# A change to a kernel

A Trainium2 kernel in raw Bass. Each change is traced through the code before it is run; then its result is given, and at the end why.

## The inputs

From the reference program:

~~~python
kernel_name = 'mk_decoder_preln_d1_seqx_r4_e2fa70'
~~~

The reference program's inputs, by name, type and shape:

~~~text
x: float32 [32, 128, 512]
ctx_512: float32 [32, 128, 128]
L0_attn_Wr: float32 [512, 512]
L0_attn_br: float32 [512]
L0_attn_Wk: float32 [512, 512]
L0_attn_bk: float32 [512]
L0_attn_Wv: float32 [512, 512]
L0_attn_bv: float32 [512]
L0_attn_Wg: float32 [512, 512]
L0_attn_bg: float32 [512]
L0_attn_Wo: float32 [512, 512]
L0_attn_bo: float32 [512]
L0_attn_ln_g: float32 [512]
L0_attn_ln_b: float32 [512]
L0_attn_maa_k: float32 [512]
L0_attn_maa_v: float32 [512]
L0_attn_maa_r: float32 [512]
L0_attn_maa_g: float32 [512]
L0_attn_time_decay: float32 [32]
L0_attn_time_faaaa: float32 [32]
L0_ffn_ln_w: float32 [512]
L0_ffn_ln_b: float32 [512]
L0_ffn_W1: float32 [2048, 512]
L0_ffn_b1: float32 [2048]
L0_ffn_W2: float32 [512, 2048]
L0_ffn_b2: float32 [512]
~~~

## The kernel

This version passes the check below. Parts that the changes do not touch are left out, as marked.

~~~python
from contextlib import ExitStack
import numpy as np
import concourse.bass as bass
from concourse import mybir
F32 = mybir.dt.float32
BF16 = mybir.dt.bfloat16
I16 = mybir.dt.int16
U16 = mybir.dt.uint16
I8 = mybir.dt.int8
ALU = mybir.AluOpType
ACT = mybir.ActivationFunctionType
AX_X = mybir.AxisListType.X
P = 128
NSEQ = 32
T = 128
C = 512
KT = C // P
H = 32
D = C // H
NKV = 8
GQ = H // NKV
# ... lines 22 to 27 stand in the diff
BLK = 32
EPS = 1e-5
# ... lines 30 to 35 left out
UNSCALE = 2.0 ** -10
TABLE_EXP = "natural_log_exp_and_others"
TABLE_GELU = "gelu_apprx_tanh_and_others"
R_WEIGHTS = ("Wv", "Wk", "Wr", "Wg", "Wo")
COLUMNS = ("bv", "bk", "br", "bg", "ln_g", "ln_b", "maa_v", "maa_k", "maa_r", "maa_g")
ROWS = ("bo", "ffn_ln_w", "ffn_ln_b", "b2")
def build(nc, x, ctx_in, weights, w12, columns, rows, heads, b1, masks_in, out):
    with ExitStack() as ctx:
        def sb(name, shape, dtype=F32):
            return ctx.enter_context(nc.sbuf_tensor(name, shape, dtype))
        named = {}
        def sem(name):
            if name not in named:
                named[name] = ctx.enter_context(nc.semaphore(name))
            return named[name]
        rt = ctx.enter_context(nc.psum_tensor("rt", [P, 4 * 512], F32))
        bank_a, bank_b, bank_o, bank_y = (ctx.enter_context(nc.psum_tensor(f"bank_{k}", [P, 512], F32)) for k in "aboy")
        def rtb(g):
            return rt[:, g * 512:(g + 1) * 512]
        wt = {k: sb(f"w_{k}", [P, KT, C]) for k in R_WEIGHTS}
        w1q = sb("w1q", [P, FT, KT, P], BF16)
        w2q = sb("w2q", [P, FT, C], BF16)
        masks = sb("masks", [P, 3 * P + 6 * HALF + 2])
        ident, headmean, centre = (masks[:, i * P:(i + 1) * P] for i in range(3))
        minus_dist, on_diagonal = (masks[:, 3 * P + i * 3 * HALF:3 * P + (i + 1) * 3 * HALF] for i in range(2))
        parity = masks[:, 3 * P + 6 * HALF:]
# ... lines 62 to 72 left out
        b1row = sb("b1row", [P, FF])
        xin = [sb(f"xin{i}", [P, C]) for i in range(3)]
# ... lines 75 to 78 left out
        shift = {k: sb(f"shift_{k}", [P, 2]) for k in "qxf"}
        xT = sb("xT", [P, KT, T + 1])
# ... lines 81 to 86 stand in the diff
        rT = sb("rT", [P, KT, T])
        rz = sb("rz", [P, KT, 4, HALF])
        att = sb("att", [P, 4, 2, 3, HALF])
        yT = sb("yT", [P, KT, T])
        gh = sb("gh", [P, KT, T])
        gt = sb("gt", [P, KT, T])
        x1 = [sb(f"x1_{i}", [P, C]) for i in range(2)]
        context = [sb(f"context{i}", [P, 3, 2 * P]) for i in range(2)]
        kv = [t[:, 0, :].rearrange("p (h c) -> p h c", c=2 * D) for t in context]
        kx, kd = ([t[:, k, :].rearrange("p (i t) -> p i t", i=2) for t in context] for k in (1, 2))
        xq = sb("xq", [P, GQ, NKV * D])
# ... lines 98 to 101 left out
        pT = sb("pT", [P, 4, GQ * T])
        oT = sb("oT", [P, GQ, T])
        odense = sb("odense", [P, GQ, T])
        oden = sb("oden", [P, T])
        rden = sb("rden", [P, H])
        x2 = [sb(f"x2_{i}", [P, C]) for i in range(3)]
        a_bf = [sb(f"a{i}", [P, C], BF16) for i in range(2)]
        hw = sb("hw", [P, C])
        hz = sb("hz", [P, 2 * C], BF16)
        h_bf = hz[:, 0:C]
        zo = sb("zo", [P, 2 * C], BF16)
        z_bf, o_bf = [hz[:, C:2 * C], zo[:, 0:C]], zo[:, C:2 * C]
        hqT = sb("hqT", [P, KT, T], BF16)
# ... lines 115 to 120 stand in the diff
        sizes = (("h", 16), ("g0", 32), ("g1", 32))
        amax = {k: sb(f"amax_{k}", [P, n]) for k, n in sizes}
        unit, pow2 = ({k: sb(f"{name}_{k}", [P, n, 2], BF16) for k, n in sizes} for name in ("unit", "pow2"))
        wv_rows = pT[:, :, :].rearrange("p g n -> p (g n)")
# ... lines 125 to 132 left out
        def in_pairs(ap):
            return ap.rearrange("p (b k two) -> p b k two", k=BLK // 2, two=2)
        def pair_per_block(ap, nb):
            return ap[:, :, :].unsqueeze(2).to_broadcast([P, nb, BLK // 2, 2])
        def heads4(ap):
            return ap.rearrange("p (h t) -> p h t", h=4)
# ... lines 139 to 150 left out
        def _(e):
# ... lines 152 to 155 left out
            def load(name):
                dst, src = once[name]
# ... lines 158 to 195 left out
                    e.wait_ge(sem("pe_dT"), n)
                e.dma_start(oden[D * i:D * i + D, :], src[D:P:32, :, :].rearrange("g j t -> g (j t)")).then_inc(sem(f"sp_oden{i}"), 16)
            def even_sums(n):
                e.wait_ge(sem("act_oT0"), n + 1)
                sums_gathered(n, 0, odense)
            def odd_outputs(n):
                e.wait_ge(sem("act_oT1"), n + 1)
                sums_gathered(n, 1, oT)
                e.wait_ge(sem("sp_oden0"), 16 * (n + 1))
                for g in range(4):
                    e.dma_start(odense[32 * g + D:32 * g + 32, :, :], oT[32 * g:32 * g + D, :, :]).then_inc(sem("sp_odense"), 16)
# ... lines 207 to 211 left out
            def w12_turned(n):
                e.wait_ge(sem("dve_w_q"), n + 1)
                k, half = n // 2 % 4, n % 2
                if n < 8:
                    dst = w1q[:, 4 * k + 2 * half:4 * k + 2 * half + 2, :, :].rearrange("p m k n -> p (m k) n")
                else:
                    dst = w2q[:, 8 * half:8 * half + 8, k * P:(k + 1) * P]
                e.dma_start(dst, wq[n % 2], transpose=True).then_inc(sem(f"sp_wT{n % 2}"), 16)
            def hidden_turned(n):
                e.wait_ge(sem("dve_hq"), n + 1)
                if n:
                    for j in range(4):
                        e.wait_ge(sem(f"pe_z{j}"), n)
                e.dma_start(hqT[:, :, :], h_bf, transpose=True).then_inc(sem("sp_hqT"), 16)
            def gelu_turned(n, i):
                e.wait_ge(sem(f"dve_gq{i}"), n + 1)
                if n:
                    e.wait_ge(sem(f"pe_down{i}"), n)
# ... lines 230 to 236 stand in the diff
                    e.wait_ge(sem(f"sp_out{i}"), 16 * len(range(i, NSEQ, 3)))
# ... lines 238 to 245 left out
            load("Wk")
# ... lines 247 to 613 left out
            hidden_turned(29)
            gelu_turned(28, 0)
            even_sums(30)
            gelu_turned(28, 1)
            odd_outputs(30)
            queries_spread(31)
            maxima_to_rows(31)
# ... lines 621 to 635 stand in the diff
        @block.tensor
        def _(e):
            def turn_x(n):
                e.wait_ge(sem("act_xn"), n + 1)
                for c in range(KT):
                    done = e.transpose(bank_o[:, c * P:(c + 1) * P], xn[:, c * P:(c + 1) * P], ident[:, :])
                done.then_inc(sem("pe_xT"), 1)
            def centre_values():
                e.wait_ge(sem("sp_Wv"), 16)
                e.wait_ge(sem("sp_masks"), 16)
                e.wait_ge(sem("sp_columns"), 16)
                for f in range(KT):
                    for c in range(KT):
                        at = f * C + c * P
# ... lines 650 to 670 left out
            def scores_r(n, i):
# ... lines 672 to 676 left out
                for mm in range(2):
                    m = 2 * i + mm
                    for side, keys, q0, q1 in pieces:
                        for g in range(4):
                            rows32 = slice(32 * g, 32 * g + 32)
                            at = (3 * mm + q0 % 3) * HALF
# ... lines 683 to 686 left out
            def values_r(n, i):
# ... lines 688 to 692 left out
                for mm in range(2):
# ... lines 694 to 697 left out
                    for a in range(2):
                        for g in range(4):
                            at = a * H * D + 2 * D * (4 * m + g)
# ... lines 701 to 706 left out
                    e.wait_ge(sem("sp_masks"), 16)
# ... lines 708 to 730 left out
            def turn_maxima(n):
                e.wait_ge(sem("dve_mx0"), n + 1)
                e.wait_ge(sem("dve_mx1"), n + 1)
                e.transpose(bank_o[:, 0:P], negm[:, :], ident[:, :]).then_inc(sem("pe_mT"), 1)
            def scores_x(n, i):
                e.wait_ge(sem("sp_neg"), 16 * (n + 1))
                for g in range(4):
                    rows32 = slice(32 * g, 32 * g + 32)
                    done = e.matmul(rtb(g), kx[n % 2][rows32, i, :], qx[rows32, i, :, :], start=True, stop=True)
# ... lines 740 to 747 stand in the diff
                for i in range(2):
                    e.wait_ge(sem(f"sp_oden{i}"), 16 * (n + 1))
                e.transpose(bank_o[:, 0:P], oden[:, :], ident[:, :]).then_inc(sem("pe_dT"), 1)
            def turn_out(n):
                e.wait_ge(sem("sp_odense"), 64 * (n + 1))
# ... lines 753 to 760 stand in the diff
                for c in range(KT):
                    done = e.matmul(bank[:, :], hqT[:, c, :], w1q[:, 4 * j:4 * j + 4, c, :],
# ... lines 763 to 773 stand in the diff
                e.wait_ge(sem("pool_zeros"), 1)
# ... lines 775 to 830 left out
            e.wait_ge(sem("act_oT0"), 1)
            values_x(0, 1)
            scores_r(2, 0)
            e.wait_ge(sem("act_oT1"), 1)
# ... lines 835 to 841 left out
            e.wait_ge(sem("dve_rd"), 1)
# ... lines 843 to 851 left out
            e.wait_ge(sem("dve_nm"), 1)
# ... lines 853 to 868 left out
            e.wait_ge(sem("act_oT0"), 2)
# ... lines 870 to 874 left out
            e.wait_ge(sem("act_oT1"), 2)
# ... lines 876 to 878 left out
            e.wait_ge(sem("dve_ze1"), 1)
            up(0, 3, bank_b)
            scores_max(2, 1)
            e.wait_ge(sem("dve_rd"), 2)
            turn_x(4)
            e.wait_ge(sem("dve_ze0"), 1)
# ... lines 885 to 891 left out
            e.wait_ge(sem("dve_ze3"), 1)
# ... lines 893 to 895 left out
            e.wait_ge(sem("dve_nm"), 2)
            turn_maxima(2)
            e.wait_ge(sem("dve_ze2"), 1)
# ... lines 899 to 918 left out
            e.wait_ge(sem("act_oT0"), 3)
# ... lines 920 to 926 left out
            e.wait_ge(sem("dve_ze1"), 2)
            up(1, 3, bank_b)
            e.wait_ge(sem("act_oT1"), 3)
            turn_sums(2)
            scores_max(3, 1)
            e.wait_ge(sem("dve_ze0"), 2)
# ... lines 933 to 935 left out
            e.wait_ge(sem("dve_rd"), 3)
# ... lines 937 to 941 left out
            e.wait_ge(sem("dve_ze3"), 2)
# ... lines 943 to 945 left out
            e.wait_ge(sem("dve_nm"), 3)
            turn_maxima(3)
            e.wait_ge(sem("dve_ze2"), 2)
# ... lines 949 to 963 left out
            e.wait_ge(sem("act_ex1"), 4)
            scores_r(5, 0)
            e.wait_ge(sem("act_oT0"), 4)
# ... lines 967 to 969 left out
            e.wait_ge(sem("act_oT1"), 4)
# ... lines 971 to 976 left out
            e.wait_ge(sem("dve_ze0"), 3)
# ... lines 978 to 980 left out
            e.wait_ge(sem("dve_ze1"), 3)
# ... lines 982 to 984 left out
            e.wait_ge(sem("dve_rd"), 4)
            turn_out(3)
            e.wait_ge(sem("dve_ze3"), 3)
# ... lines 988 to 990 left out
            e.wait_ge(sem("dve_ze2"), 3)
# ... lines 992 to 994 left out
            e.wait_ge(sem("dve_nm"), 4)
# ... lines 996 to 1013 left out
            e.wait_ge(sem("act_ex1"), 5)
            scores_r(6, 0)
            e.wait_ge(sem("act_oT0"), 5)
            values_x(4, 1)
            up(3, 1, bank_b)
            e.wait_ge(sem("act_oT1"), 5)
# ... lines 1020 to 1027 left out
            e.wait_ge(sem("dve_ze1"), 4)
# ... lines 1029 to 1032 left out
            e.wait_ge(sem("dve_ze0"), 4)
            up(3, 2, bank_a)
            e.wait_ge(sem("dve_rd"), 5)
            turn_out(4)
            e.wait_ge(sem("dve_ze3"), 4)
# ... lines 1038 to 1040 left out
            e.wait_ge(sem("dve_ze2"), 4)
# ... lines 1042 to 1044 left out
            e.wait_ge(sem("dve_nm"), 5)
# ... lines 1046 to 1067 left out
            e.wait_ge(sem("act_oT0"), 6)
            values_x(5, 1)
            scores_r(7, 0)
            e.wait_ge(sem("dve_ze1"), 5)
            up(4, 3, bank_b)
            e.wait_ge(sem("act_oT1"), 6)
# ... lines 1074 to 1078 left out
            e.wait_ge(sem("dve_ze0"), 5)
# ... lines 1080 to 1084 left out
            e.wait_ge(sem("dve_rd"), 6)
            turn_out(5)
            e.wait_ge(sem("dve_ze3"), 5)
# ... lines 1088 to 1090 left out
            e.wait_ge(sem("dve_ze2"), 5)
# ... lines 1092 to 1094 left out
            e.wait_ge(sem("dve_nm"), 6)
# ... lines 1096 to 1117 left out
            e.wait_ge(sem("act_oT0"), 7)
# ... lines 1119 to 1123 left out
            e.wait_ge(sem("dve_ze1"), 6)
# ... lines 1125 to 1127 left out
            e.wait_ge(sem("dve_ze0"), 6)
            up(5, 2, bank_a)
            e.wait_ge(sem("act_oT1"), 7)
            turn_x(9)
            scores_max(7, 1)
            e.wait_ge(sem("dve_ze3"), 6)
# ... lines 1134 to 1138 left out
            e.wait_ge(sem("dve_rd"), 7)
            turn_out(6)
            e.wait_ge(sem("dve_ze2"), 6)
# ... lines 1142 to 1144 left out
            e.wait_ge(sem("dve_nm"), 7)
# ... lines 1146 to 1167 left out
            e.wait_ge(sem("act_oT0"), 8)
            values_x(7, 1)
            scores_r(9, 0)
            e.wait_ge(sem("dve_ze0"), 7)
# ... lines 1172 to 1175 left out
            e.wait_ge(sem("act_oT1"), 8)
# ... lines 1177 to 1179 left out
            e.wait_ge(sem("dve_ze1"), 7)
            up(6, 3, bank_b)
            e.wait_ge(sem("dve_rd"), 8)
# ... lines 1183 to 1186 left out
            e.wait_ge(sem("dve_ze3"), 7)
# ... lines 1188 to 1190 left out
            e.wait_ge(sem("dve_ze2"), 7)
# ... lines 1192 to 1194 left out
            e.wait_ge(sem("dve_nm"), 8)
# ... lines 1196 to 1217 left out
            e.wait_ge(sem("act_ex1"), 9)
            scores_r(10, 0)
            e.wait_ge(sem("act_oT0"), 9)
# ... lines 1221 to 1224 left out
            e.wait_ge(sem("dve_ze0"), 8)
# ... lines 1226 to 1228 left out
            e.wait_ge(sem("act_oT1"), 9)
            turn_sums(8)
            e.wait_ge(sem("dve_ze1"), 8)
            up(7, 3, bank_b)
            e.wait_ge(sem("dve_rd"), 9)
# ... lines 1234 to 1237 left out
            e.wait_ge(sem("dve_ze3"), 8)
# ... lines 1239 to 1241 left out
            e.wait_ge(sem("dve_ze2"), 8)
# ... lines 1243 to 1245 left out
            e.wait_ge(sem("dve_nm"), 9)
# ... lines 1247 to 1267 left out
            e.wait_ge(sem("dve_ze1"), 9)
            up(8, 3, bank_b)
            e.wait_ge(sem("act_oT0"), 10)
# ... lines 1271 to 1275 left out
            e.wait_ge(sem("act_oT1"), 10)
# ... lines 1277 to 1279 left out
            e.wait_ge(sem("dve_ze0"), 9)
            up(8, 2, bank_a)
            e.wait_ge(sem("dve_rd"), 10)
# ... lines 1283 to 1286 left out
            e.wait_ge(sem("dve_ze3"), 9)
# ... lines 1288 to 1290 left out
            e.wait_ge(sem("dve_ze2"), 9)
# ... lines 1292 to 1294 left out
            e.wait_ge(sem("dve_nm"), 10)
# ... lines 1296 to 1316 left out
            e.wait_ge(sem("act_oT0"), 11)
            values_x(10, 1)
            scores_r(12, 0)
            e.wait_ge(sem("dve_ze1"), 10)
# ... lines 1321 to 1323 left out
            e.wait_ge(sem("dve_ze0"), 10)
            up(9, 2, bank_a)
            e.wait_ge(sem("act_oT1"), 11)
# ... lines 1327 to 1329 left out
            e.wait_ge(sem("dve_rd"), 11)
# ... lines 1331 to 1335 left out
            e.wait_ge(sem("dve_ze3"), 10)
# ... lines 1337 to 1339 left out
            e.wait_ge(sem("dve_ze2"), 10)
# ... lines 1341 to 1343 left out
            e.wait_ge(sem("dve_nm"), 11)
# ... lines 1345 to 1365 left out
            e.wait_ge(sem("act_oT0"), 12)
# ... lines 1367 to 1370 left out
            e.wait_ge(sem("dve_ze1"), 11)
# ... lines 1372 to 1374 left out
                e.wait_ge(sem("act_oT1"), n - 2)
# ... lines 1376 to 1378 left out
                e.wait_ge(sem("dve_ze0"), n - 3)
                up(n - 4, 2, bank_a)
                e.wait_ge(sem("dve_rd"), n - 2)
# ... lines 1382 to 1385 left out
                e.wait_ge(sem("dve_ze3"), n - 3)
# ... lines 1387 to 1389 left out
                e.wait_ge(sem("dve_ze2"), n - 3)
# ... lines 1391 to 1393 left out
                e.wait_ge(sem("dve_nm"), n - 2)
# ... lines 1395 to 1415 left out
                e.wait_ge(sem("act_oT0"), n - 1)
                values_x(n - 2, 1)
                scores_r(n, 0)
                e.wait_ge(sem("dve_ze1"), n - 2)
# ... lines 1420 to 1422 left out
            e.wait_ge(sem("act_oT1"), 24)
# ... lines 1424 to 1429 left out
            e.wait_ge(sem("dve_ze0"), 23)
            up(22, 2, bank_a)
            scores_max(24, 1)
            e.wait_ge(sem("dve_rd"), 24)
            turn_out(23)
            e.wait_ge(sem("dve_ze3"), 23)
# ... lines 1436 to 1438 left out
            e.wait_ge(sem("dve_ze2"), 23)
# ... lines 1440 to 1442 left out
            e.wait_ge(sem("dve_nm"), 24)
# ... lines 1444 to 1464 left out
            e.wait_ge(sem("act_ex1"), 25)
            scores_r(26, 0)
            e.wait_ge(sem("act_oT0"), 25)
            values_x(24, 1)
            e.wait_ge(sem("dve_ze1"), 24)
# ... lines 1470 to 1475 left out
            e.wait_ge(sem("dve_ze0"), 24)
            up(23, 2, bank_a)
            e.wait_ge(sem("act_oT1"), 25)
            turn_sums(24)
            scores_max(25, 1)
            e.wait_ge(sem("dve_rd"), 25)
            turn_x(27)
            e.wait_ge(sem("dve_ze3"), 24)
# ... lines 1484 to 1492 left out
            e.wait_ge(sem("dve_nm"), 25)
            turn_maxima(25)
            e.wait_ge(sem("dve_ze2"), 24)
# ... lines 1496 to 1509 left out
            e.wait_ge(sem("act_oT0"), 26)
# ... lines 1511 to 1519 left out
            e.wait_ge(sem("act_oT1"), 26)
            turn_sums(25)
            scores_max(26, 1)
            e.wait_ge(sem("dve_ze1"), 25)
            up(24, 3, bank_b)
            e.wait_ge(sem("dve_ze0"), 25)
# ... lines 1526 to 1531 left out
            e.wait_ge(sem("dve_rd"), 26)
            turn_x(28)
            e.wait_ge(sem("dve_ze3"), 25)
# ... lines 1535 to 1539 left out
            e.wait_ge(sem("dve_nm"), 26)
# ... lines 1541 to 1764 left out
            e.wait_ge(sem("dve_ze1"), 30)
            up(29, 3, bank_b)
            e.wait_ge(sem("dve_rd"), 31)
            turn_maxima(31)
            e.wait_ge(sem("act_neg"), 32)
            turn_out(30)
            scores_x(31, 0)
            e.wait_ge(sem("dve_nm"), 31)
# ... lines 1773 to 1776 left out
            e.wait_ge(sem("act_oT0"), 32)
            values_x(31, 1)
            down(29, 1)
# ... lines 1780 to 1807 stand in the diff
            def norm_stats(name, src):
                e.bn_stats(stats[name][:, :], src).then_inc(sem(f"dve_mv_{name}"), 1)
            def norm_mv(name, n):
# ... lines 1811 to 1815 left out
                if name != "g":
                    e.wait_ge(sem(f"dve_mv_{name}"), 3 * n + 2)
                    e.tensor_scalar(shift[name][:, 0:1], mv[name][:, 0:1], -1.0, None,
                                    ALU.mult).then_inc(sem(f"dve_mv_{name}"), 1)
# ... lines 1820 to 1822 left out
            def stats_x(n):
# ... lines 1824 to 1830 stand in the diff
                norm_stats("g", a_bf[n % 2][:, :])
# ... lines 1832 to 1834 left out
            def mixed(n, name):
# ... lines 1836 to 1838 left out
                for c in range(KT):
                    done = e.scalar_tensor_tensor(mix[name][:, c, :], xx[:, c, :], col[f"maa_{name}"][:, c:c + 1],
                                                  xT[:, c, 1:T + 1], ALU.mult, ALU.add)
# ... lines 1842 to 1871 left out
            def gated_y(n):
                e.wait_ge(sem("dve_yz"), n + 1)
                e.tensor_tensor(yT[:, :, :], yT[:, :, :], gh[:, :, :], ALU.add).then_inc(sem("dve_yT"), 1)
            def first_sum(n):
                e.wait_ge(sem("pe_out"), n + 1)
                e.wait_ge(sem("pool_xb"), n + 1)
                if n >= 2:
                    e.wait_ge(sem("pool_x2"), n - 1)
                e.tensor_tensor(x1[n % 2][:, :], bank_y[:, :], xin[n % 3][:, :], ALU.add).then_inc(sem("dve_x1"), 1)
            def maxima(n, i):
# ... lines 1882 to 1884 left out
                e.tensor_reduce(negm[:, 0:H].rearrange("p (g a j) -> p g j a", g=4, a=2)[:, :, 2 * i:2 * i + 2, :],
                                rt[:, :].rearrange("p (g j a s) -> p g j a s", g=4, j=2, a=2), AX_X, ALU.max,
                                negate=True).then_inc(sem(f"dve_mx{i}"), 1)
            def denominators(n):
# ... lines 1889 to 1905 stand in the diff
                    e.wait_ge(sem("sp_rows"), 16 * 4)
                    e.wait_ge(sem("sp_wT1"), turned(15))
                e.scalar_tensor_tensor(hw[:, :], a_bf[n % 2][:, :], mv["g"][:, 0:1], row["ffn_ln_w"][:, :],
                                       ALU.subtract, ALU.mult).then_inc(sem("dve_hchain"), 1)
            def hidden(n):
                e.wait_ge(sem("dve_hchain"), 5 * n + 1)
                e.wait_ge(sem("act_rs_g"), 2 * n + 2)
                if n:
                    e.wait_ge(sem("sp_hqT"), 16 * n)
                else:
                    e.wait_ge(sem("sp_wT0"), turned(14))
                e.scalar_tensor_tensor(h_bf, hw[:, :], rstd["g"][:, 0:1], row["ffn_ln_b"][:, :],
                                       ALU.mult, ALU.add).then_inc(sem("dve_hchain"), 1)
            def block_max(key, src, after, n, name):
                e.wait_ge(sem(after), n)
                e.tensor_reduce(amax[key][:, :], blocks(src), AX_X, ALU.max,
                                apply_absolute_value=True).then_inc(sem(name), 1)
# ... lines 1923 to 1932 left out
            def hidden_max(n):
                block_max("h", h_bf, "dve_hchain", 5 * n + 2, "dve_hchain")
# ... lines 1935 to 1937 left out
            def hidden_scale(n):
                e.wait_ge(sem("dve_hchain"), 5 * n + 5)
                e.tensor_tensor(in_pairs(h_bf.bitcast(I16)), in_pairs(h_bf), pair_per_block(unit["h"], 16),
                                ALU.mult).then_inc(sem("dve_hint"), 1)
            def hidden_quantised(n):
                e.wait_ge(sem("dve_hint"), n + 1)
                e.scalar_tensor_tensor(blocks(h_bf), blocks(h_bf.bitcast(I16)), MOST, per_block(pow2["h"], 16),
# ... lines 1945 to 1973 stand in the diff
                    e.wait_ge(sem("dve_res"), n)
                    e.wait_ge(sem("pool_y"), n)
                e.scalar_tensor_tensor(o_bf, bank_y[:, :], UNSCALE, row["b2"][:, :], ALU.mult,
                                       ALU.add).then_inc(sem("dve_o"), 1)
            def residual(n):
                e.wait_ge(sem("dve_o"), n + 1)
# ... lines 1980 to 1985 stand in the diff
                e.tensor_reduce(amax[key][:, :], blocks(wst[n % 2]), AX_X, ALU.max,
# ... lines 1987 to 1989 left out
            def w12_quantise(n):
# ... lines 1991 to 1993 left out
                e.tensor_tensor(in_pairs(wq[n % 2]), in_pairs(w_int[n % 2]), pair_per_block(pow2[f"g{n % 2}"], 32),
                                ALU.mult).then_inc(sem("dve_w_q"), 1)
            def distances(i):
                e.wait_ge(sem("dve_rate"), 1)
                e.wait_ge(sem("sp_masks"), 16)
                e.tensor_tensor(squares_of(wm[:, i, :, :, :, :]), by_kind(minus_dist), by_head(rate, i), ALU.mult).then_inc(sem(f"dve_distance{i}"), 1)
            def bonus_added(i):
                e.wait_ge(sem(f"act_wm{i}"), 1)
                e.wait_ge(sem("pool_diagonal"), i + 1)
                half = wm[:, i, :, :, :, :].rearrange("p g m k t -> p (g m k t)")
# ... lines 2004 to 3385 left out
            second_out(29)
            residual(29)
            up_out(30, 0, bank_a)
            denominators(31)
# ... lines 3390 to 3395 stand in the diff
            up_out(30, 3, bank_b)
# ... lines 3397 to 3405 left out
            gelu_max(30, 1)
# ... lines 3407 to 3430 stand in the diff
                per = 2 if name == "g" else 3
                e.wait_ge(sem(f"dve_mv_{name}"), per * n + 2)
# ... lines 3433 to 3436 left out
            def rstd_exp(name, n):
                per = 2 if name == "g" else 3
                e.wait_ge(sem(f"act_rs_{name}"), per * n + 1)
                e.activation(rstd[name][:, :], logv[name][:, :], ACT.Exp, scale=-0.5).then_inc(sem(f"act_rs_{name}"), 1)
# ... lines 3441 to 3513 left out
            def head_rstd(n):
                e.wait_ge(sem("act_expv"), 2 * n + 1)
                e.activation(yT[:, :, :], yT[:, :, :], ACT.Exp, scale=-0.5).then_inc(sem("act_expv"), 1)
            def queries_x(n):
# ... lines 3518 to 3522 left out
                e.activation(qdense[:, :, :], heads4(rtb(0)), ACT.Copy).then_inc(sem("act_qdense"), 1)
            def maxima_turned(n):
                e.wait_ge(sem("pe_mT"), n + 1)
                if n:
                    e.wait_ge(sem("sp_neg"), 16 * n)
# ... lines 3528 to 3538 stand in the diff
                if n:
                    e.wait_ge(sem("pe_ot"), n)
                    e.wait_ge(sem("sp_oden0"), 16 * n)
                    e.wait_ge(sem("sp_odense"), 64 * n)
                e.activation(odense[:, :, :], heads4(bank_o[:, :]), ACT.Copy).then_inc(sem("act_oT0"), 1)
            def out_odd(n):
# ... lines 3545 to 3548 left out
                e.activation(oT[:, :, :], heads4(bank_o[:, :]), ACT.Copy).then_inc(sem("act_oT1"), 1)
            def values_copied(n):
# ... lines 3551 to 3554 left out
                e.activation(vp[0:HALF, :, :], vz[0:HALF, 0:H * D].rearrange("p (q c) -> p q c", q=PAIRS),
# ... lines 3556 to 3566 stand in the diff
                e.activation(half, half, ACT.Exp).then_inc(sem(f"act_wm{i}"), 1)
            def w12_rounded(n):
# ... lines 3569 to 3573 left out
                e.activation(w_int[n % 2].bitcast(I8)[:, 1::2], wst[n % 2], ACT.Copy).then_inc(sem("act_w_int"), 1)
            def centred():
                e.wait_ge(sem("pe_centred"), 1)
                e.activation(wt["Wv"][:, :, :].rearrange("p k n -> p (k n)"), rt[:, :], ACT.Copy).then_inc(sem("act_Wv"), 1)
                e.activation(bv_row[:, :], bank_y[:, :], ACT.Copy).then_inc(sem("act_Wv"), 1)
            def rate_exp():
                e.wait_ge(sem("sp_heads"), 16)
                e.activation(rate[:, :], rate[:, :], ACT.Exp).then_inc(sem("act_rate"), 1)
# ... lines 3582 to 4739 left out
            rstd_log("g", 31)
            rstd_exp("g", 31)
# ... lines 4742 to 4751 stand in the diff
                e.wait_ge(sem("dve_xx"), n + 1)
                if n:
                    e.wait_ge(sem(f"pe_{name}"), n)
                for c in range(KT):
                    done = e.tensor_scalar(mix[name][:, c, :], xx[:, c, :], col[f"maa_{name}"][:, c:c + 1], 1.0,
                                           ALU.mult, ALU.mult)
                done.then_inc(sem(f"pool_part{name}"), 1)
                e.wait_ge(sem(f"pool_part{name}"), n + 1)
                e.tensor_tensor(mix[name][:, :, :], mix[name][:, :, :], xT[:, :, 1:T + 1],
                                ALU.add).then_inc(sem(f"pool_mix{name}"), 1)
            def by_parity(n):
# ... lines 4763 to 4766 left out
                else:
                    e.wait_ge(sem("sp_masks"), 16)
# ... lines 4769 to 4771 left out
                e.tensor_scalar(rz[:, :, 3, :], rT[:, :, 0:HALF], parity[:, 1:2], 1.0, ALU.mult,
                                ALU.mult).then_inc(sem("pool_rz"), 1)
            def with_bias(n):
# ... lines 4775 to 4778 left out
                e.tensor_tensor(xin[n % 3][:, :], xin[n % 3][:, :], row["bo"][:, :], ALU.add).then_inc(sem("pool_xb"), 1)
            def gate_parts(n):
                e.wait_ge(sem("dve_gate"), n + 1)
                e.tensor_tensor(gh[:, :, :], gt[:, :, :], per_col(half_ln[:, 1, :]), ALU.mult).then_inc(sem("pool_G2"), 1)
                e.wait_ge(sem("pool_G2"), n + 1)
                e.tensor_tensor(gt[:, :, :], gt[:, :, :], per_col(half_ln[:, 0, :]), ALU.mult).then_inc(sem("pool_G1"), 1)
            def gate_rstd(n):
                e.wait_ge(sem("act_expv"), 2 * n + 2)
                e.wait_ge(sem("pool_G1"), n + 1)
                e.tensor_tensor(gt[:, :, :], gt[:, :, :], yT[:, :, :], ALU.mult).then_inc(sem("pool_rsG"), 1)
            def second_sum(n):
# ... lines 4790 to 4796 stand in the diff
            def last_sum(n):
                e.wait_ge(sem("dve_res"), n + 1)
                e.tensor_tensor(x2[n % 3][:, :], x2[n % 3][:, :], o_bf, ALU.add).then_inc(sem("pool_y"), 1)
            def w12_scaled(n):
                w = blocks(wst[n % 2])
                e.wait_ge(sem("dve_w_pow2"), n + 1)
                e.tensor_tensor(w, w, per_block(unit[f"g{n % 2}"], 32), ALU.mult).then_inc(sem("pool_w_scale"), 1)
# ... lines 4804 to 4807 left out
            def bonuses(i):
                if i:
                    e.wait_ge(sem("dve_wm"), 1)
                else:
# ... lines 4812 to 4817 stand in the diff
                e.memset(qx[:, :, :, :], 0.0)
                e.memset(negm[:, H:], 0.0)
                e.memset(oden[:, :], 0.0)
                e.memset(eps[:, :], EPS)
                e.memset(eps_head[:, :], EPS_HEAD).then_inc(sem("pool_zeros"), 1)
# ... lines 4823 to 4828 stand in the diff
            w12_scaled(1)
# ... lines 4830 to 5145 left out
            last_sum(26)
            last_sum(27)
            second_sum(29)
# ... lines 5149 to 5152 left out
            gelu_scale(29, 0)
            last_sum(28)
# ... lines 5155 to 5167 stand in the diff
    distance = np.where(s < t, s + 1 - t, -NEVER)
    kinds = [np.concatenate([distance[:HALF, :HALF]] * 2)] + [distance[:, HALF:]] * 2
    diagonals = [np.concatenate([np.eye(HALF)] * 2)] + [np.eye(P)[:, HALF:]] * 2
    return np.concatenate([
        np.eye(P),
        (head[:, None] == head[None, :]) / D,
        np.eye(P) - (head[:, None] == head[None, :]) / D,
# ... lines 5175 to 5214 left out
~~~

## The check

Each version is built for the chip and then run in the instruction-level simulator with its race detector on. The run must end, and the outputs must be finite and agree with the reference within bounds. A version can fail by a data race, a semaphore race, a deadlock, NaN or inf, wrong values, a read of memory that it has not written, or a refusal by the build. The simulator fills memory that was never written with NaN and refuses most reads of bytes that still belong to an earlier tile. The race detector takes semaphore waits and drains, with what follows from them, as order. Queue order serves between TensorE's matmuls and transposes, except in the row-tile case below; on another engine it does not order a compute instruction's write after an earlier compute instruction's read, whatever the distance. It also counts as data races, when nothing orders them, two engines on one PSUM bank and 32-partition quadrant, reads included; two matmuls from different row tiles of one tiling mode into one bank and quadrant; and two Pool instructions in which different Q7 cores both read or both write the same 16 partitions, the cores being counted from each operand's start partition. A wait on an engine's compute instruction covers its earlier compute instructions. Most reads of SBUF or PSUM bytes last written under another tensor's name are refused, padding included.

## Change 1, to the kernel above

~~~diff
--- before.py
+++ after.py
@@ -22,6 +22,7 @@
 FF = 4 * C
 FT = FF // P
 HALF = T // 2
+LAST = NSEQ - 1
 PAIRS = H // 2
 ODD = H * D + D
 PIECES = 16
@@ -81,6 +82,8 @@
         xx = sb("xx", [P, KT, T])
         xn = xx[:, :, :].rearrange("p k t -> p (k t)")
         mix = {k: sb(f"mix_{k}", [P, KT, T]) for k in "vkrg"}
+        place = sb("place", [P, D + P])
+        ident_bf = sb("ident_bf", [P, P], BF16)
         vz = sb("vz", [P, ODD + H * D + D])
         vp = sb("vp", [P, PAIRS, 2 * D])
         kT = sb("kT", [P, KT, T])
@@ -115,6 +118,15 @@
         gmem = sb("gmem", [P, FF])
         g_bf = gmem[:, 0:FF // 2].bitcast(BF16)
         gqT = gmem[:, FF // 2:FF].bitcast(BF16).rearrange("p (t n) -> p t n", t=FT)
+        last_g, last_gT = (wt["Wk"][:, 2 * i:2 * i + 2, :].bitcast(BF16) for i in range(2))
+        last_g = last_g.rearrange("p k n -> p (k n)")
+        last_gT = last_gT.rearrange("p k (t n) -> p (k t) n", n=P)
+        last_z = wt["Wg"][:, 0:2, :].bitcast(BF16).rearrange("p k n -> p (k n)")
+        last_pT = wt["Wr"]
+        def z_of(n, j):
+            return last_z[:, j * C:(j + 1) * C] if n == LAST else z_bf[j % 2]
+        def g_half(n, i):
+            return (last_g if n == LAST else g_bf)[:, 2 * C * i:2 * C * (i + 1)]
         wst = [gmem[:, i * (FF // 2):(i + 1) * (FF // 2)] for i in range(2)]
         w_int = [t[:, :].bitcast(I16) for t in (x2[2], zo)]
         wq = [hz[:, :], hw[:, :].bitcast(BF16)]
@@ -230,7 +242,10 @@
                 e.dma_start(gqT[:, 8 * i:8 * i + 8, :], g_bf[:, 2 * C * i:2 * C * (i + 1)],
                             transpose=True).then_inc(sem(f"sp_gqT{i}"), 16)
             def store(n):
-                e.wait_ge(sem("pool_y"), n + 1)
+                if n == LAST:
+                    e.wait_ge(sem("dve_res"), n + 2)
+                else:
+                    e.wait_ge(sem("pool_y"), n + 1)
                 e.dma_start(out[n], x2[n % 3][:, :]).then_inc(sem(f"sp_out{n % 3}"), 16)
             def outputs_landed():
                 for i in range(3):
@@ -621,15 +636,10 @@
             gelu_turned(29, 0)
             gelu_turned(29, 1)
             store(28)
-            even_sums(31)
             hidden_turned(30)
-            odd_outputs(31)
             store(29)
-            hidden_turned(31)
             gelu_turned(30, 0)
             gelu_turned(30, 1)
-            gelu_turned(31, 0)
-            gelu_turned(31, 1)
             store(30)
             store(31)
             outputs_landed()
@@ -740,8 +750,9 @@
                 done.then_inc(sem(f"pe_Xt{i}"), 1)
             def values_x(n, i):
                 e.wait_ge(sem(f"act_ex{i}"), n + 1)
+                src = last_pT if (n, i) == (LAST, 1) else pT
                 for g in range(4):
-                    done = e.matmul(bank_o[32 * g:32 * g + 32, :], kv[n % 2][:, 2 * g + i, :], pT[:, g, :],
+                    done = e.matmul(bank_o[32 * g:32 * g + 32, :], kv[n % 2][:, 2 * g + i, :], src[:, g, :],
                                     start=True, stop=True)
                 done.then_inc(sem(f"pe_Xo{i}"), 1)
             def turn_sums(n):
@@ -753,8 +764,41 @@
                 for j in range(GQ):
                     done = e.transpose(bank_o[:, j * P:(j + 1) * P], odense[:, j, :], ident[:, :])
                 done.then_inc(sem("pe_ot"), 1)
+            def last_even(n):
+                e.wait_ge(sem("act_oT0"), n + 1)
+                e.wait_ge(sem("pool_place"), 1)
+                for j in range(GQ):
+                    e.matmul(rtb(j)[:, 0:P], odense[:, j, :], place[:, D:D + P], start=True, stop=False)
+            def last_odd(n):
+                e.wait_ge(sem("act_oT1"), n + 1)
+                for i, src in enumerate((odense, oT)):
+                    for j in range(GQ):
+                        at = 4 * (GQ * i + j)
+                        done = e.matmul(bank_o[:, at:at + 4], src[:, j, :], ident[:, D:P:32], start=True, stop=True)
+                done.then_inc(sem("pe_dT"), 1)
+                for j in range(GQ):
+                    done = e.matmul(rtb(j)[:, 0:P], oT[:, j, :], place[:, 0:P], start=False, stop=True)
+                done.then_inc(sem("pe_ot"), 1)
+            def turn_hidden(n):
+                e.wait_ge(sem("dve_hq"), n + 1)
+                e.wait_ge(sem("pool_place"), 1)
+                for c in range(KT):
+                    done = e.matmul(bank_a[:, c * T:(c + 1) * T], h_bf[:, c * P:(c + 1) * P], ident_bf[:, :],
+                                    start=True, stop=True)
+                done.then_inc(sem("pe_turned"), 1)
+            def turn_gelu(n, i):
+                e.wait_ge(sem(f"dve_gq{i}"), n + 1)
+                for k, bank in enumerate((bank_a, bank_b)):
+                    for c in range(KT):
+                        at = 2 * C * i + C * k + P * c
+                        done = e.matmul(bank[:, c * T:(c + 1) * T], last_g[:, at:at + P], ident_bf[:, :],
+                                        start=True, stop=True)
+                done.then_inc(sem("pe_turned"), 1)
             def up(n, j, bank):
-                e.wait_ge(sem("sp_hqT"), 16 * (n + 1))
+                if n == LAST:
+                    e.wait_ge(sem("act_turned"), 1)
+                else:
+                    e.wait_ge(sem("sp_hqT"), 16 * (n + 1))
                 if n == 0:
                     for k in (2 * j, 2 * j + 1):
                         e.wait_ge(sem(f"sp_wT{k % 2}"), turned(k))
@@ -763,11 +807,16 @@
                                     start=(c == 0), stop=(c == KT - 1))
                 done.then_inc(sem(f"pe_z{j}"), 1)
             def down(n, i):
-                e.wait_ge(sem(f"sp_gqT{i}"), 16 * (n + 1))
+                if n == LAST:
+                    e.wait_ge(sem("act_turned"), i + 2)
+                    e.wait_ge(sem("dve_turned"), i + 1)
+                else:
+                    e.wait_ge(sem(f"sp_gqT{i}"), 16 * (n + 1))
+                turned_g = last_gT if n == LAST else gqT
                 if n == 0:
                     e.wait_ge(sem(f"sp_wT{i}"), turned(14 + i))
                 for t in range(8 * i, 8 * i + 8):
-                    done = e.matmul(bank_y[:, :], gqT[:, t, :], w2q[:, t, :], start=(t == 0), stop=(t == FT - 1))
+                    done = e.matmul(bank_y[:, :], turned_g[:, t, :], w2q[:, t, :], start=(t == 0), stop=(t == FT - 1))
                 done.then_inc(sem(f"pe_down{i}"), 1)
             def start_pe():
                 e.wait_ge(sem("sp_masks"), 16)
@@ -1780,28 +1829,34 @@
             e.wait_ge(sem("dve_ze2"), 30)
             up(30, 0, bank_a)
             e.wait_ge(sem("act_oT1"), 32)
-            turn_sums(31)
+            e.wait_ge(sem("act_ex1"), 32)
+            last_even(31)
+            last_odd(31)
             e.wait_ge(sem("dve_ze3"), 30)
             up(30, 1, bank_b)
-            e.wait_ge(sem("dve_rd"), 32)
-            turn_out(31)
             e.wait_ge(sem("dve_ze0"), 31)
             up(30, 2, bank_a)
             e.wait_ge(sem("dve_ze1"), 31)
             up(30, 3, bank_b)
-            e.wait_ge(sem("dve_ze3"), 31)
-            up(31, 1, bank_b)
-            e.wait_ge(sem("dve_ze2"), 31)
-            up(31, 0, bank_a)
-            e.wait_ge(sem("dve_ze1"), 32)
-            up(31, 3, bank_b)
-            e.wait_ge(sem("dve_ze0"), 32)
-            up(31, 2, bank_a)
             e.wait_ge(sem("dve_o"), 30)
             down(30, 0)
             down(30, 1)
+            e.wait_ge(sem("dve_ze0"), 31)
+            e.wait_ge(sem("dve_ze2"), 31)
+            turn_hidden(31)
+            e.wait_ge(sem("dve_nm"), 32)
+            up(31, 0, rtb(0))
+            up(31, 1, rtb(1))
+            up(31, 2, rtb(2))
+            up(31, 3, rtb(3))
+            e.wait_ge(sem("act_turned"), 1)
+            e.wait_ge(sem("dve_ze3"), 31)
+            turn_gelu(31, 0)
             e.wait_ge(sem("dve_o"), 31)
             down(31, 0)
+            e.wait_ge(sem("act_turned"), 2)
+            e.wait_ge(sem("dve_turned"), 1)
+            turn_gelu(31, 1)
             down(31, 1)
         @block.vector
         def _(e):
@@ -1824,7 +1879,10 @@
                 e.wait_ge(sem("dve_x1"), n + 1)
                 norm_stats("x", x1[n % 2][:, :])
             def stats_f(n):
-                e.wait_ge(sem("pool_x2"), n + 1)
+                if n == LAST:
+                    e.wait_ge(sem("dve_nm"), n + 2)
+                else:
+                    e.wait_ge(sem("pool_x2"), n + 1)
                 norm_stats("f", x2[n % 3][:, :])
             def stats_g(n):
                 e.wait_ge(sem("act_a"), n + 1)
@@ -1889,17 +1947,28 @@
                 e.wait_ge(sem("pe_dT"), n + 1)
                 if n:
                     e.wait_ge(sem("dve_nm"), n)
+                if n == LAST:
+                    sums = bank_o[:, 0:H].rearrange("p (i j g) -> p i g j", i=2, j=GQ)
+                else:
+                    sums = bank_o[:, 0:H].rearrange("p (i g j) -> p i g j", g=4, i=2)
                 e.reciprocal(rden[:, :].rearrange("p (g i j) -> p i g j", g=4, i=2),
-                             bank_o[:, 0:H].rearrange("p (i g j) -> p i g j", g=4, i=2)).then_inc(sem("dve_rd"), 1)
+                             sums).then_inc(sem("dve_rd"), 1)
             def normalise_o(n):
                 e.wait_ge(sem("dve_rd"), n + 1)
                 e.wait_ge(sem("pe_ot"), n + 1)
                 if n >= 3:
                     e.wait_ge(sem(f"sp_out{n % 3}"), 16 * (n // 3))
+                if n == LAST:
+                    outputs = rt[:, :].rearrange("p (j c) -> p j c", j=GQ)[:, :, 0:P].rearrange("p j (h d) -> p h j d", d=D)
+                else:
+                    outputs = bank_o[:, :].rearrange("p (j h d) -> p h j d", j=GQ, d=D)
                 e.tensor_tensor(x2[n % 3][:, :].rearrange("p (h j d) -> p h j d", h=NKV, d=D),
-                                bank_o[:, :].rearrange("p (j h d) -> p h j d", j=GQ, d=D),
+                                outputs,
                                 rden[:, :].rearrange("p (h j) -> p h j", j=GQ).unsqueeze(3).to_broadcast([P, NKV, GQ, D]),
                                 ALU.mult).then_inc(sem("dve_nm"), 1)
+            def second_sum(n):
+                e.wait_ge(sem("dve_nm"), n + 1)
+                e.tensor_tensor(x2[n % 3][:, :], x2[n % 3][:, :], x1[n % 2][:, :], ALU.add).then_inc(sem("dve_nm"), 1)
             def weighted(n):
                 e.wait_ge(sem("dve_mv_g"), 2 * n + 2)
                 if n == 0:
@@ -1945,29 +2014,43 @@
                                        ALU.min, ALU.mult).then_inc(sem("dve_hq"), 1)
             def up_out(n, j, bank):
                 e.wait_ge(sem(f"pe_z{j}"), n + 1)
-                if j >= 2:
+                if n == LAST:
+                    pass
+                elif j >= 2:
                     e.wait_ge(sem(f"act_ge{j - 2}"), n + 1)
                 elif n:
                     e.wait_ge(sem(f"act_ge{j + 2}"), n)
                 else:
                     e.wait_ge(sem("sp_b1"), 16)
-                e.scalar_tensor_tensor(z_bf[j % 2], bank[:, :], UNSCALE, b1row[:, j * C:(j + 1) * C], ALU.mult,
+                e.scalar_tensor_tensor(z_of(n, j), bank[:, :], UNSCALE, b1row[:, j * C:(j + 1) * C], ALU.mult,
                                        ALU.add).then_inc(sem(f"dve_ze{j}"), 1)
             def gelu_max(n, i):
                 e.wait_ge(sem(f"act_ge{2 * i}"), n + 1)
-                block_max(f"g{i}", g_bf[:, 2 * C * i:2 * C * (i + 1)], f"act_ge{2 * i + 1}", n + 1, f"dve_gchain{i}")
+                block_max(f"g{i}", g_half(n, i), f"act_ge{2 * i + 1}", n + 1, f"dve_gchain{i}")
             def gelu_pow2(n, i):
                 block_floor(f"g{i}", f"dve_gchain{i}", 4 * n + 1)
                 block_pow2(f"g{i}", 32, f"dve_gchain{i}", 4 * n + 2).then_inc(sem(f"dve_gchain{i}"), 1)
+            def gelu_scale(n, i):
+                half = g_half(n, i)
+                e.wait_ge(sem(f"dve_gchain{i}"), 4 * n + 3)
+                e.tensor_tensor(in_pairs(half), in_pairs(half), pair_per_block(unit[f"g{i}"], 32),
+                                ALU.mult).then_inc(sem("dve_gchain1"), 1)
             def gelu_round(n, i):
-                half = g_bf[:, 2 * C * i:2 * C * (i + 1)]
-                e.wait_ge(sem(f"pool_gsc{i}"), n + 1)
+                half = g_half(n, i)
+                if n == LAST and i == 1:
+                    e.wait_ge(sem("dve_gchain1"), 4 * n + 4)
+                else:
+                    e.wait_ge(sem(f"pool_gsc{i}"), n + 1)
                 e.tensor_scalar(half.bitcast(I16), half, MOST, None, ALU.min).then_inc(sem(f"dve_gchain{i}"), 1)
             def gelu_quantised(n, i):
-                half = g_bf[:, 2 * C * i:2 * C * (i + 1)]
-                e.wait_ge(sem(f"dve_gchain{i}"), 4 * n + 4)
+                half = g_half(n, i)
+                e.wait_ge(sem(f"dve_gchain{i}"), 4 * n + (5 if (n, i) == (LAST, 1) else 4))
                 e.tensor_tensor(in_pairs(half), in_pairs(half.bitcast(I16)), pair_per_block(pow2[f"g{i}"], 32),
                                 ALU.mult).then_inc(sem(f"dve_gq{i}"), 1)
+            def gelu_copied(n, i):
+                e.wait_ge(sem("pe_turned"), i + 2)
+                e.tensor_scalar(last_gT[:, 8 * i + 4:8 * i + 8, :], heads4(bank_b[:, :]), 1.0, None,
+                                ALU.mult).then_inc(sem("dve_turned"), 1)
             def second_out(n):
                 e.wait_ge(sem("pe_down1"), n + 1)
                 if n:
@@ -1980,6 +2063,9 @@
                 if n:
                     e.wait_ge(sem("pool_y"), n)
                 e.tensor_tensor(o_bf, a_bf[n % 2][:, :], o_bf, ALU.add).then_inc(sem("dve_res"), 1)
+            def last_sum(n):
+                e.wait_ge(sem("dve_res"), n + 1)
+                e.tensor_tensor(x2[n % 3][:, :], x2[n % 3][:, :], o_bf, ALU.add).then_inc(sem("dve_res"), 1)
             def w12_scale(n):
                 key = f"g{n % 2}"
                 e.wait_ge(sem(f"sp_w{n % 2}"), 16 * (n // 2 + 1))
@@ -3390,6 +3476,7 @@
             up_out(30, 1, bank_b)
             normalise_o(31)
             gelu_max(30, 0)
+            second_sum(31)
             stats_f(31)
             norm_mv("f", 31)
             gelu_pow2(30, 0)
@@ -3407,24 +3494,28 @@
             gelu_round(30, 0)
             gelu_quantised(30, 0)
             gelu_pow2(30, 1)
-            up_out(31, 1, bank_b)
             gelu_round(30, 1)
             gelu_quantised(30, 1)
-            up_out(31, 0, bank_a)
-            up_out(31, 3, bank_b)
+            up_out(31, 0, rtb(0))
+            up_out(31, 1, rtb(1))
             gelu_max(31, 0)
             gelu_pow2(31, 0)
-            up_out(31, 2, bank_a)
+            up_out(31, 2, rtb(2))
+            up_out(31, 3, rtb(3))
+            second_out(30)
+            residual(30)
+            gelu_round(31, 0)
+            gelu_quantised(31, 0)
+            gelu_copied(31, 0)
             gelu_max(31, 1)
-            gelu_round(31, 0)
             gelu_pow2(31, 1)
-            gelu_quantised(31, 0)
-            second_out(30)
+            gelu_scale(31, 1)
             gelu_round(31, 1)
             gelu_quantised(31, 1)
-            residual(30)
+            gelu_copied(31, 1)
             second_out(31)
             residual(31)
+            last_sum(31)
         @block.scalar
         def _(e):
             def rstd_log(name, n):
@@ -3528,11 +3619,14 @@
                 e.activation(negT[:, :], bank_o[0:H, 0:T], ACT.Copy).then_inc(sem("act_neg"), 1)
             def weights_x(n, i):
                 e.wait_ge(sem(f"pe_Xt{i}"), n + 1)
-                if i == 1:
+                dst = last_pT if (n, i) == (LAST, 1) else pT
+                if (n, i) == (LAST, 1):
+                    pass
+                elif i == 1:
                     e.wait_ge(sem("pe_Xo0"), n + 1)
                 elif n:
                     e.wait_ge(sem("pe_Xo1"), n)
-                e.activation(pT[:, :, :].rearrange("p g n -> p (g n)"), rt[:, :], ACT.Exp,
+                e.activation(dst[:, :, :].rearrange("p g n -> p (g n)"), rt[:, :], ACT.Exp,
                              scale=float(D) ** -0.5).then_inc(sem(f"act_ex{i}"), 1)
             def out_even(n):
                 e.wait_ge(sem("pe_Xo0"), n + 1)
@@ -3556,11 +3650,21 @@
                              ACT.Copy).then_inc(sem("act_vp"), 1)
             def gelu(n, j):
                 e.wait_ge(sem(f"dve_ze{j}"), n + 1)
-                if n:
+                if n == LAST:
+                    pass
+                elif n:
                     e.wait_ge(sem(f"sp_gqT{j // 2}"), 16 * n)
                 else:
                     e.wait_ge(sem("dve_w_q"), PIECES)
-                e.activation(g_bf[:, j * C:(j + 1) * C], z_bf[j % 2], ACT.Gelu_apprx_tanh).then_inc(sem(f"act_ge{j}"), 1)
+                e.activation(g_half(n, j // 2)[:, j % 2 * C:(j % 2 + 1) * C], z_of(n, j), ACT.Gelu_apprx_tanh).then_inc(sem(f"act_ge{j}"), 1)
+            def hidden_copied(n):
+                e.wait_ge(sem("pe_turned"), 1)
+                for j in range(4):
+                    e.wait_ge(sem(f"pe_z{j}"), n)
+                e.activation(hqT[:, :, :], heads4(bank_a[:, :]), ACT.Copy).then_inc(sem("act_turned"), 1)
+            def gelu_copied(n, i):
+                e.wait_ge(sem("pe_turned"), i + 2)
+                e.activation(last_gT[:, 8 * i:8 * i + 4, :], heads4(bank_a[:, :]), ACT.Copy).then_inc(sem("act_turned"), 1)
             def decays(i):
                 half = wm[:, i, :, :, :, :].rearrange("p g m k t -> p (g m k t)")
                 e.wait_ge(sem(f"dve_distance{i}"), 1)
@@ -4742,10 +4846,13 @@
             e.preload_act_table_set(TABLE_GELU)
             gelu(30, 3)
             gelu(30, 2)
+            hidden_copied(31)
+            gelu(31, 0)
             gelu(31, 1)
-            gelu(31, 0)
+            gelu(31, 2)
             gelu(31, 3)
-            gelu(31, 2)
+            gelu_copied(31, 0)
+            gelu_copied(31, 1)
         @block.gpsimd
         def _(e):
             def mixed(n, name):
@@ -4790,7 +4897,7 @@
                 e.wait_ge(sem("dve_nm"), n + 1)
                 e.tensor_tensor(x2[n % 3][:, :], x2[n % 3][:, :], x1[n % 2][:, :], ALU.add).then_inc(sem("pool_x2"), 1)
             def gelu_scale(n, i):
-                half = g_bf[:, 2 * C * i:2 * C * (i + 1)]
+                half = g_half(n, i)
                 e.wait_ge(sem(f"dve_gchain{i}"), 4 * n + 3)
                 e.tensor_tensor(blocks(half), blocks(half), per_block(unit[f"g{i}"], 32),
                                 ALU.mult).then_inc(sem(f"pool_gsc{i}"), 1)
@@ -4812,6 +4919,12 @@
                     e.wait_ge(sem("sp_masks"), 16)
                     e.wait_ge(sem("sp_heads"), 16)
                 e.tensor_tensor(squares_of(att[:, :, :, :, :]), by_kind(on_diagonal), by_head(bonus, i), ALU.mult).then_inc(sem("pool_diagonal"), 1)
+            def placing():
+                e.wait_ge(sem("sp_masks"), 16)
+                e.memset(place[:, 0:D], 0.0)
+                e.tensor_scalar(ident_bf[:, :], ident[:, :], 1.0, 1.0, ALU.mult, ALU.mult)
+                e.tensor_scalar(place[:, D:D + P], ident[:, :], parity[:, 0:1], 1.0, ALU.mult,
+                                ALU.mult).then_inc(sem("pool_place"), 1)
             def zeros():
                 e.memset(vz[:, :], 0.0)
                 e.memset(xT[:, :, 0:1], 0.0)
@@ -4823,6 +4936,7 @@
                 e.wait_ge(sem("sp_columns"), 16)
                 e.wait_ge(sem("dve_columns"), 1)
             zeros()
+            placing()
             bonuses(0)
             low_bytes()
             w12_scaled(0)
@@ -5155,13 +5269,10 @@
             second_sum(30)
             gelu_scale(29, 1)
             last_sum(29)
-            second_sum(31)
             gelu_scale(30, 0)
             gelu_scale(30, 1)
             gelu_scale(31, 0)
-            gelu_scale(31, 1)
             last_sum(30)
-            last_sum(31)
 def constants():
     s, t = np.arange(P)[:, None], np.arange(T)[None, :]
     head = np.arange(P) // D
~~~

### Trace

1. Hunks in order.
- `LAST = 31`; new SBUF `place` [128,144] F32 and `ident_bf` [128,128] BF16.
- Views of finished weights: `last_g`, `last_gT` in Wk, `last_z` in Wg, `last_pT` = Wr.
- SP: `store(31)` waits `dve_res`; the four gather/transposing DMA calls of sequence 31 are gone.
- PE: `values_x(31,1)` reads `last_pT`; new `last_even`, `last_odd`, `turn_hidden`, `turn_gelu`; `up`/`down` take other waits; new tail order; `rtb(0..3)` hold `up(31,*)`.
- DVE: new views in `denominators`/`normalise_o`, own `second_sum`, `gelu_scale`, `gelu_copied`, `last_sum`, new tail.
- ACT: `weights_x(31,1)` into Wr, `gelu(31,*)` in new buffers, `hidden_copied`, `gelu_copied`.
- Pool: `placing()`; `second_sum(31)`, `gelu_scale(31,1)`, `last_sum(31)` removed.
- Semaphores added: `pool_place`, `pe_turned`, `act_turned`, `dve_turned`.

2. Shapes of the views. `wt["Wk"][:, 0:2, :]` is 2·512·4 = 4096 B, so 2048 bf16 = FF. `last_gT` is [P,2,1024] regrouped into 16 tiles of 128; strides 1024 and 128 with t = 8 merge. `last_z` is 2048 wide, four slices of 512. Wr is [P,4,512], and pT is [P,4,GQ*T] = [P,4,512]. Growth is 576 + 256 = 832 B per partition; a total cannot be formed.

3. Does anything still read Wr, Wk or Wg when they are overwritten? `weights_x(31,1)` waits `pe_Xt1` ≥ 32. The printed calls pair `values_x(7,1)` with `scores_r(9,0)` and `values_x(n-2,1)` with `scores_r(n,0)`, so the r, k, g projections of 31 stand on PE well before `scores_x(31,1)`. PE matmuls complete in program order, so that count covers them. `up_out(31,j)` writes Wg after `pe_z{j}` ≥ 32, and `gelu(31,j)` writes Wk after `dve_ze{j}` ≥ 32; both come later still. Same tensor names, so no stale-name read: each slice is written before it is read.

4. `place`. Pool waits `sp_masks`, zeroes columns 0:16, and writes `ident * parity[:,0:1]` at 16:144. The increment rides on the third Pool instruction, which covers the earlier two. None reads another's output. `last_even` and `turn_hidden` wait `pool_place`. The operands are SBUF, legal for Pool. Neighbour `bonuses(0)` waits `sp_masks` too, so no new startup cycle.

5. Attention algebra. `values_x` leaves row 32g+d for output d < 16 and row 32g+16 for the denominator. `last_even` multiplies by `place[:,16:144]`, where even rows map to the same column if parity column 0 marks even heads (its definition is left out; nothing printed contradicts it). `last_odd` uses `place[:,0:128]`: row p goes to column p+16, so 32g+d goes to 32g+16+d, the place the removed DMA gave it. Rows multiplied by zero come from `kv`; their fill is left out. The old `turn_sums` chain read only row 32g+16, so finite padding there is an unseen requirement.

6. Denominators. `ident[:, D:P:32]` picks columns 16, 48, 80, 112. Column 4*(4i+j)+g then holds head group g, parity i, query j, and the new view "(i j g) -> i g j" matches. `outputs` takes the first 128 columns of each bank of rt, (j, h d) to h j d: [128,8,4,16]. Consistent.

7. PSUM of that part. Before `last_even` PE waits `act_oT1` ≥ 32 and `act_ex1` ≥ 32, so ACT has read rt, and the row-tiled `scores_x` writes are complete. `start=True, stop=False` opens one group per bank of rt; the matmuls between go to `bank_o`; `start=False` then adds into bits set by `last_even`. No second start falls in those banks. `bank_o` was last read by `out_odd`, closed by `act_oT1`. The eight 4-column products each start and finish alone, so the bit clearing that the Trainium skill's PSUM page describes costs nothing. DVE reads `bank_o` after `pe_dT` = 32, and PE writes only rt after that. `normalise_o` reads rt after `pe_ot` = 32.

8. rt reuse. `up(31,0,rtb(0))` comes after `e.wait_ge(sem("dve_nm"), 32)`, the 32nd increment being `normalise_o(31)`. DVE reads `rtb(j)` after `pe_z{j}` while PE writes other banks. Closed.

9. bank_a and bank_b. `turn_hidden` waits `dve_ze0` and `dve_ze2` ≥ 31, so both bank_a reads of sequence 30 are over. `turn_gelu(31,0)` waits `act_turned` ≥ 1 and `dve_ze3` ≥ 31, with `dve_ze1` ≥ 31 earlier. `turn_gelu(31,1)` waits `act_turned` ≥ 2, `dve_turned` ≥ 1. ACT reads only bank_a and DVE only bank_b. No collision.

10. Transposes. `matmul(out, h_bf chunk, ident_bf)` gives chunk.T in fp32; `hidden_copied` lays it as hqT[p,c,t]. It waits `pe_z0..3` ≥ 31, so `up(30)` has read hqT and its DMA has landed before. `turn_gelu(i)`: at = 1024i + 512k + 128c gives t = 8i+4k+c; ACT writes 8i..8i+3, DVE 8i+4..8i+7. `down` waits `act_turned` ≥ i+2 and `dve_turned` ≥ i+1: right counts.

11. Counters. `dve_gchain1` for n=31: starts at 124; max, floor, pow2 bring 127; `gelu_scale` waits 127, makes 128; `gelu_round` waits 128, makes 129; `gelu_quantised` waits 129. `dve_nm`: normalise 32, `second_sum` 33, `stats_f` waits 33. `dve_res`: residual 32, `last_sum` waits 32, makes 33, `store(31)` waits 33. `dve_hq` and `dve_gq{i}` reach 32 for PE. Each counter has one incrementing engine.

12. DVE write after read. Could `gelu_pow2(31,0)` overwrite `pow2["g0"]` while `gelu_quantised(30,0)` reads it? `up_out(31,0)` first waits `pe_z0` = 32; PE reaches that after `down(30,0)`, which waits `sp_gqT0`, which follows `dve_gq0` = 31. Same for g1 through `down(30,1)`. Pool's unit reads are closed by `pool_gsc` in `gelu_round(30,*)`. Last, `last_sum` writes x2[1], which ACT read before `act_a` and DVE waited for in `stats_g`.

13. Deadlock. PE: `last_odd`, `up(30,1..3)`, `down(30,*)`, `turn_hidden(31)`, `up(31,*)`. `down(30,1)` needs `gelu_quantised(30,1)`, which DVE runs before `up_out(31,0)`. ACT `hidden_copied` comes after `gelu(30,2)`, then four gelus in DVE's order. `gelu_max(31,0)` needs `act_ge0` and `act_ge1`, available. `second_out(30)` needs `pe_down1` = 31, done before. PE's `dve_o` ≥ 31 follows `turn_gelu(31,0)`, which needs `dve_gq0` = 32, issued after `second_out(30)`; no cycle. Pool `gelu_scale(31,0)` waits gchain0 127, then `last_sum(30)`, giving `pool_y` 31 for `second_out(31)`. SP stores 29, 30, 31 follow in order. `normalise_o(31)` needs `sp_out1` = 160, `store(28)`, which stands before `hidden_turned(30)`.

14. Removed increments. `pool_x2` ends at 31, `pool_y` at 31, `pe_dT` and `pe_ot` still at 32. The printed waits on the shortened counts are `first_sum` (30) and `residual` (31). The ACT function that forms `a` is left out; a `pool_x2` = 32 wait there would hang, but none is printed.

15. Forecast. Every printed edge closes. The riskiest access is the reuse of rt by `last_even`, then by `up(31,*)`, closed by `act_ex1` ≥ 32 and `dve_nm` ≥ 32. Residual doubt lies only in unseen lines (kv padding, ACT's wait). The forecast is a pass.

Verdict before the run: it passes the check (chance of passing: 85 in 100).

### Result

The version passed the check.

## Why change 1 passed

A near version deadlocked:

~~~text
DeadlockException: Deadlock detected!
simulate(): machine quiescent with 9 timeline(s) still parked — deadlock:
  Core 0: DVE waits for PE, PE waits for DVE.
  Core 0: DVE is stuck at I-15280 (EventSemaphore, just before kernel.py:1953): pe_dT (Sem142) is 31 and must be >= 32. PE I-10807 (Matmult, kernel.py:777) would add 1, but comes 34 instructions after I-10768, where PE is stuck.
  Core 0: PE is stuck at I-10768 (EventSemaphore, just before kernel.py:806): dve_ze1 (Sem199) is 30 and must be >= 31. DVE I-15284 (TensorScalarPtr, kernel.py:2024) would add 1, but comes 3 instructions after I-15280, where DVE is stuck; 1 more instruction would add to it.
[cut]
~~~

From that version to this one:

~~~diff
--- before.py
+++ after.py
@@ -1829,4 +1829,8 @@
             e.wait_ge(sem("dve_ze2"), 30)
             up(30, 0, bank_a)
+            e.wait_ge(sem("act_oT1"), 32)
+            e.wait_ge(sem("act_ex1"), 32)
+            last_even(31)
+            last_odd(31)
             e.wait_ge(sem("dve_ze3"), 30)
             up(30, 1, bank_b)
@@ -1838,7 +1842,4 @@
             down(30, 0)
             down(30, 1)
-            e.wait_ge(sem("act_ex1"), 32)
-            last_even(31)
-            last_odd(31)
             e.wait_ge(sem("dve_ze0"), 31)
             e.wait_ge(sem("dve_ze2"), 31)
~~~

The place most easily broken is the in-order tail of PE against that of DVE. DVE issues `denominators(31)` before `up_out(30, 1, bank_b)`, and `denominators(31)` waits for `pe_dT` at 32, which only `last_odd(31)` supplies. PE's `up(30, 3, bank_b)` waits for `dve_ze1` at 31, which only `up_out(30, 1, bank_b)` supplies at that point. So `last_odd(31)` must stand before that PE wait. Here it follows `up(30, 0, bank_a)`, behind the waits on `act_oT1` and `act_ex1`, and the chain moves on.

The near version put `last_even(31)` and `last_odd(31)` after `down(30, 1)`. Its message shows the cycle: DVE at I-15280 has `pe_dT` 31 of 32, and PE's I-10807 that would raise it stands 34 instructions behind I-10768, where PE waits for `dve_ze1` at 31. DVE's I-15284, which would raise that, stands 4 ids behind I-15280. The two hunks move these calls with the wait on `act_ex1`, and add a wait on `act_oT1`, which `last_odd` makes itself in any case.

The rule is from the code and the message: each engine passes its waits in program order, so an increment placed behind a blocked wait never comes. The same cycle would stall a chip; that is not run.

The trace in hindsight. The forecast was right. Step 13 decided it: it puts `last_odd` before `up(30,1..3)` and finds no cycle. It never names the edge that matters, `denominators(31)` standing before `up_out(30, 1, bank_b)`, so the closure is incomplete. Step 1 is false in "the four gather/transposing DMA calls": five calls are removed, `even_sums(31)`, `odd_outputs(31)`, `hidden_turned(31)`, `gelu_turned(31, 0)` and `gelu_turned(31, 1)`. Step 7 is too wide in "PE writes only rt after that": PE goes on to write `bank_a`, `bank_b` and `bank_y`, and what holds is that it never writes `bank_o` again. Step 14 lists too few waits on the shortened counts: `second_out(31)` waits for `pool_y` at 31, as step 13 itself says, and `stats_f(30)` and `store(30)` wait for `pool_x2` and `pool_y` at 31; all are met. Steps 3, 5, 12 and 14 rested partly on left-out lines (the projections, the fill of `kv`, ACT's read before `act_a`, ACT's wait); the run settles for the simulator that none breaks the version.

To carry over. When a block that raises a semaphore is moved along one engine's queue, list the other engine's instructions behind the wait on it, and check that the block stands before every wait which those instructions must satisfy.
